# A change to a kernel

A Trainium2 kernel in Tile. Each change is traced through the code before it is run; then its result is given, and at the end why.

## The inputs

The reference program's inputs, by name, type and shape:

~~~text
x: float32 [3125, 256]
src: int32 [53125]
dst: int32 [53125]
edge_attr_3: float32 [53125, 3]
edge_type_8: int32 [53125]
L0_gnn_Wl1: float32 [256, 256]
L0_gnn_Wr1: float32 [256, 256]
L0_gnn_att1: float32 [4, 64]
L0_gnn_b1: float32 [256]
L0_gnn_Wl2: float32 [256, 256]
L0_gnn_Wr2: float32 [256, 256]
L0_gnn_att2: float32 [1, 256]
L0_gnn_b2: float32 [256]
L0_ffn_W_fx: float32 [256, 512]
L0_ffn_b_fx: float32 [512]
L0_ffn_W_x: float32 [256, 512]
L0_ffn_b_x: float32 [512]
L0_ffn_W_slice: float32 [64, 64]
L0_ffn_b_slice: float32 [64]
L0_ffn_W_q: float32 [64, 64]
L0_ffn_W_k: float32 [64, 64]
L0_ffn_W_v: float32 [64, 64]
L0_ffn_W_out: float32 [512, 256]
L0_ffn_b_out: float32 [256]
L0_ffn_temperature: float32 [1, 8, 1, 1]
L1_gnn_weight: float32 [8, 256, 256]
L1_gnn_h_bias: float32 [256]
L1_gnn_loop_weight: float32 [256, 256]
L1_ffn_W_gat: float32 [256, 16]
L1_ffn_att_src: float32 [4, 4]
L1_ffn_att_dst: float32 [4, 4]
L1_ffn_b_gat: float32 [16]
L1_ffn_ln_gamma: float32 [16]
L1_ffn_ln_beta: float32 [16]
L1_ffn_W1: float32 [4, 256, 512]
L1_ffn_b1: float32 [4, 512]
L1_ffn_W2: float32 [4, 512, 256]
L1_ffn_b2: float32 [4, 256]
L1_ffn_edge_index: int32 [2, 65536]
L2_gnn_W1: float32 [256, 256]
L2_gnn_b1: float32 [256]
L2_gnn_W2: float32 [256, 256]
L2_gnn_b2: float32 [256]
L2_ffn_router_w: float32 [32, 256]
L2_ffn_router_b: float32 [32]
L2_ffn_W1: float32 [32, 256, 64]
L2_ffn_b1: float32 [32, 64]
L2_ffn_W2: float32 [32, 64, 256]
L2_ffn_b2: float32 [32, 256]
L3_gnn_W: float32 [256, 256]
L3_gnn_a_src: float32 [8, 32]
L3_gnn_a_dst: float32 [8, 32]
L3_gnn_edge_W: float32 [256, 3]
L3_gnn_edge_b: float32 [256]
L3_gnn_bias: float32 [256]
L3_ffn_Wg: float32 [256, 8]
L3_ffn_bg: float32 [8]
L3_ffn_W1: float32 [8, 256, 1024]
L3_ffn_b1: float32 [8, 1024]
L3_ffn_W2: float32 [8, 1024, 256]
L3_ffn_b2: float32 [8, 256]
~~~

## The kernel

This version passes the check below. Parts that the changes do not touch are left out, as marked.

~~~python
import itertools
import math
from contextlib import ExitStack
from types import SimpleNamespace
import concourse.bass as bass
import concourse.tile as tile
from concourse import mybir
from concourse._compat import with_exitstack
from concourse.masks import make_identity
F32 = mybir.dt.float32
BF16 = mybir.dt.bfloat16
I32 = mybir.dt.int32
# ... lines 13 to 17 left out
P = 128
D = 256
KD = D // P
N = 3125
NT = (N + P - 1) // P
NP = NT * P
# ... lines 24 to 33 left out
def parts(tc, a, k, X, XNT):
    nc = tc.nc
    dram, ident, ident_b, lane, ones = k.dram, k.ident, k.ident_b, k.lane, k.ones
# ... lines 37 to 69 left out
    def layernorm(into=None):
# ... lines 71 to 91 left out
        T = n_edge_tiles(n_edges)
        words = 8 if extra else 2
        TW = -(-T // WG) * WG
        win = keep.tile([1, TW], I32, name=name + "_win")
# ... lines 96 to 110 left out
        nc.vector.tensor_scalar(past, d_i, float(N), None, op0=ALU.is_ge)
# ... lines 112 to 121 left out
        before = sp.tile([P, P], F32, name="before")
# ... lines 123 to 133 left out
        ends = sp.tile([P, NT], F32, name="ends")
# ... lines 135 to 139 left out
        pos = sp.tile([parts, J], F32, name="pos")
        nc.vector.tensor_scalar(pos, w_f, float(NT), DROPPED, op0=ALU.is_ge, op1=ALU.mult)
# ... lines 142 to 148 left out
        pos_i = keep.tile([parts, J], I32, name=name + "_pos")
        nc.vector.tensor_copy(pos_i, pos)
        tile_no = sp.tile([1, TW], F32, name="tile_no")
        nc.gpsimd.iota(tile_no, pattern=[[1, TW]], base=0, channel_multiplier=0,
                       allow_small_or_imprecise_dtypes=True)
# ... lines 154 to 177 left out
        T = n_edge_tiles(dst.shape[0])
# ... lines 179 to 195 left out
        T = n_edge_tiles(P * k.route[0].shape[1])
        rec, pos_i, win = (keep.tile(list(d.shape), d.dtype, name=f"route_{n}")
                           for n, d in zip(("rec0", "pos", "win"), k.route))
# ... lines 199 to 211 left out
    def gather(pool, table, width, idx, name="g"):
        g = pool.tile([P, width], F32, name=name)
        gather.last = nc.gpsimd.indirect_dma_start(out=g, out_offset=None, in_=table,
                                                  in_offset=bass.IndirectOffsetOnAxis(ap=idx, axis=0))
        return g
# ... lines 217 to 297 left out
    def sum_edges(T, rec, win, table, idx_word, acc, width, count=False):
        with tc.tile_pool(name="sg", bufs=6) as sg, tc.tile_pool(name="sw", bufs=3) as sw, \
# ... lines 300 to 316 left out
        at = pool.tile([P, s.shape[1]], F32, name=name + "_at")
# ... lines 318 to 324 left out
        nc.gpsimd.iota(iota_e, pattern=[[0, NT], [1, E]], base=0, channel_multiplier=0,
                       allow_small_or_imprecise_dtypes=True)
# ... lines 327 to 357 left out
    def moe(E, F, gates, w1, b1, w2, b2):
        FC = F // P
        with tc.tile_pool(name="mw", bufs=2) as mw, tc.tile_pool(name="mc", bufs=1) as mc:
# ... lines 361 to 365 left out
            with tc.tile_pool(name="mps", bufs=3, space=PSUM) as mps, tc.tile_pool(name="mh", bufs=2) as mh:
# ... lines 367 to 376 left out
                        ht = mh.tile([P, FC, 512], F32, name="ht")
# ... lines 378 to 391 left out
    def gatv2(wl, wr, att, H, rec, win, T, O):
        C = D // H
        table = dram.tile([NP, H * (C + 1)], F32, name=f"gat{H}")
        with tc.tile_pool(name="gp", bufs=1) as gp:
# ... lines 396 to 400 left out
            M = gp.tile([P, NT, H], F32, name="M")
# ... lines 402 to 456 left out
    def layer_slices():
        H, C, INNER = 8, 64, 512
        PR = H // 2
        with tc.tile_pool(name="sc", bufs=1) as sc, tc.tile_pool(name="sk", bufs=2) as sk:
# ... lines 461 to 484 left out
            with tc.tile_pool(name="tkp", bufs=1, space=PSUM) as tkp, \
                    tc.tile_pool(name="slp", bufs=1, space=PSUM) as slp:
# ... lines 487 to 499 left out
                        fx = sk.tile([P, PR, P + 1], F32, name="fx")
# ... lines 501 to 528 left out
            at = sc.tile([P, PR, C], F32, name="at")
# ... lines 530 to 592 left out
    def layer_rgcn(rec, win, T, deg):
        R = 8
# ... lines 595 to 627 left out
    def gat_gates(gc, O, hg, tmp, rows, iota_e=None):
        H, C = 4, 4
        HC, n = H * C, O.shape[1]
        S = [P, n, HC]
# ... lines 632 to 654 left out
    def layer_gat_moe(rec, win, T):
        H, C = 4, 4
        HC = H * C
# ... lines 658 to 660 left out
        with tc.tile_pool(name="gc", bufs=1) as gc:
# ... lines 662 to 685 left out
            M = gc.tile([P, NT, H], F32, name="M")
# ... lines 687 to 697 left out
    def layer_gcn(rec, win, T, deg):
        with tc.tile_pool(name="nc_", bufs=1) as cp, tc.tile_pool(name="ncw", bufs=2) as cw:
            XN = cp.tile([P, NT, D], F32, name="XN")
# ... lines 701 to 734 left out
    def layer_switch():
        E, H = 32, 64
        PR = E // 2
        with tc.tile_pool(name="wc", bufs=1) as wc:
# ... lines 739 to 764 left out
            with tc.tile_pool(name="wps", bufs=3, space=PSUM) as wps, tc.tile_pool(name="wh", bufs=2) as wh:
                for c, n in CHUNKS:
                    ht = wh.tile([P, PR, 512], F32, name="hts")
# ... lines 768 to 783 left out
    def layer_gat_attr(rec, win, T):
# ... lines 785 to 788 left out
        with tc.tile_pool(name="ac", bufs=1) as ac:
# ... lines 790 to 798 left out
            M = ac.tile([P, NT, H], F32, name="M")
# ... lines 800 to 843 left out
    def layer_moe():
        E = 8
        with tc.tile_pool(name="fc", bufs=1) as fc:
# ... lines 847 to 849 left out
            with tc.tile_pool(name="fps", bufs=2, space=PSUM) as fps:
# ... lines 851 to 857 left out
def general(tc, a, out, k):
    nc = tc.nc
    with tc.tile_pool(name="gconst", bufs=1) as const:
        X = const.tile([P, NT, D], F32, name="X")
        XNT = const.tile([P, KD, NP], F32, name="XNT")
# ... lines 863 to 877 left out
        rec, win, T = f.sort_edges("edges", const, a["src"], a["dst"], 125, main_extra)
# ... lines 879 to 893 left out
EP = 125
EJ = E // EP
# ... lines 896 to 915 left out
TOT = sum(KS)
DC = KS[0] + 3
GD = 20
BATCH = 5
RJ = 512
RQ = N // 25
R1W = 568
R1S = R1W + 16
RC = 16
# ... lines 925 to 930 left out
W1 = D + 1
# ... lines 932 to 935 left out
def gather(nc, out_, table, idx):
    return nc.gpsimd.indirect_dma_start(out=out_, out_offset=None, in_=table, in_offset=index(idx))
def scatter(tc, group, table, idx, in_, **bounds):
    s = tc.nc.gpsimd.indirect_dma_start(out=table, out_offset=index(idx), in_=in_, in_offset=None, **bounds)
    tc.declare_no_dep(s.ins, group=group, reason="each node has a row of its own")
    tc.add_to_no_dep_group(group, s.ins)
def pipeline(tc, seq, bufs, lead, fetch, steps, tail, beside=None, pace=2):
    at = SimpleNamespace(fetched=0, step=0, live=0, tails=[])
    n = len(seq)
    def turn():
        for _ in range(2):
# ... lines 947 to 999 left out
def by_degree(tc, k, pool, psum, name, cls, total, slots, record, table, bad, ranks=None, into=None):
    nc = tc.nc
    R, M = cls.shape[0], cls.shape[1]
    cls_f = pool.tile([P, DC], F32, name="cls_f")
    nc.gpsimd.iota(cls_f, pattern=[[1, DC]], base=0, channel_multiplier=0, allow_small_or_imprecise_dtypes=True)
    before = pool.tile([P, P], F32, name="before")
# ... lines 1006 to 1010 left out
    S = [R, DC, M]
# ... lines 1012 to 1057 left out
        for _ in range(4):
            yield 0
def turned_round(nc, k, pool, psum, rank_i, record, into, first):
    R, M = rank_i.shape[0], rank_i.shape[1]
    part = pool.tile([R, M], I32, name="tr_i")
    V = pool.tile([R, M, 5], F32, name="tr_v")
    low = pool.tile([R, 2, M], F32, name="tr_l")
# ... lines 1065 to 1067 left out
        nc.vector.tensor_single_scalar(part, whole, 255, op=ALU.bitwise_and)
        nc.vector.tensor_copy(V[:, :, 2 * i], part)
        nc.vector.tensor_single_scalar(part, whole, 8, op=ALU.logical_shift_right)
# ... lines 1071 to 1075 left out
    nc.vector.tensor_single_scalar(part, rank_i, 7, op=ALU.logical_shift_right)
    nc.vector.tensor_copy(low[:, 1, :], part)
    yield 0
    B = pool.tile([R, M, P], BF16, name="tr_b")
# ... lines 1080 to 1082 left out
    A = pool.tile([R, M, NT], BF16, name="tr_a")
# ... lines 1084 to 1089 left out
    ps = psum(5 * NT)
# ... lines 1091 to 1094 left out
    vals = pool.tile([P, 5, NT], F32, name="tr_o")
# ... lines 1096 to 1103 left out
        at = pool.tile([P, 1], F32, name="tr_p")
        nc.gpsimd.iota(at, pattern=[[0, 1]], base=g * P, channel_multiplier=1, allow_small_or_imprecise_dtypes=True)
        nc.vector.scalar_tensor_tensor(at, at, float(first), at, op0=ALU.is_ge, op1=ALU.mult)
# ... lines 1107 to 1118 left out
    nc.gpsimd.iota(u, pattern=[[0, RJ // P], [1, P]], base=0, channel_multiplier=0)
# ... lines 1120 to 1122 left out
    nc.vector.tensor_scalar(here, d_i, float(N), None, op0=ALU.is_lt)
# ... lines 1124 to 1149 left out
def prologue(tc, a, k):
    nc, dram, ident, ones = tc.nc, k.dram, k.ident, k.ones
# ... lines 1152 to 1156 left out
    with tc.tile_pool(name="pr", bufs=1) as pr, tc.tile_pool(name="prw", bufs=3) as prw, \
            tc.tile_pool(name="prp", bufs=1, space=PSUM) as prp, \
# ... lines 1159 to 1168 left out
        nc.gpsimd.iota(n_f, pattern=[[P, NT]], base=0, channel_multiplier=1,
                       allow_small_or_imprecise_dtypes=True)
# ... lines 1171 to 1174 left out
        fps = prp.tile([P, P], F32, name="s_ps", bufs=2)[:, :EP]
# ... lines 1176 to 1184 left out
        S = pr.tile([P, NT + 1], F32, name="S")
        nc.vector.memset(S[:, NT:], float(E))
        for b in range(0, NT, BATCH):
            less = prw.tile([P, BATCH, EJ], F32, name="less", bufs=2)
            for i in range(BATCH):
                t = b + i
                rows = prw.tile([P, EJ], I32, name="rows", bufs=6)
# ... lines 1192 to 1204 left out
        real = pr.tile([P, NT], F32, name="real")
        nc.vector.tensor_scalar(real, n_f, float(N), None, op0=ALU.is_lt)
# ... lines 1207 to 1217 left out
        for _ in by_degree(tc, k, pr, lambda n: prp.tile([P, P], F32, name="s_ps", bufs=2)[:, :n], "perm", cls,
# ... lines 1219 to 1231 left out
        at = pr.tile([EP, EJ, 3], F32, name="attr")
# ... lines 1233 to 1244 left out
        ends = pr.tile([EP, EJ], F32, name="ends")
# ... lines 1246 to 1250 left out
        nc.vector.scalar_tensor_tensor(real, deg, 0.5, real, op0=ALU.is_lt, op1=ALU.mult)
# ... lines 1252 to 1264 left out
        for t in range(NT):
# ... lines 1266 to 1271 left out
            xt = prw.tile([P, KD, P], F32, name="xt0")
# ... lines 1273 to 1284 left out
def quick(ctx: ExitStack, tc: tile.TileContext, a: dict, out: bass.AP, k):
    nc, dram, ident, ident_b, ones = tc.nc, k.dram, k.ident, k.ident_b, k.ones
    q = ctx.enter_context(tc.tile_pool(name="q", bufs=1))
    X = q.tile([P, NT, D], F32, name="X")
    XNT = q.tile([P, KD, NP], F32, name="XNT")
    f = parts(tc, a, k, X, XNT)
    PR = q.tile([P, NT, 4], F32, name="PR")
# ... lines 1292 to 1306 left out
    nc.gpsimd.iota(slot, pattern=[[1, KS[0]]], base=0, channel_multiplier=0,
                   allow_small_or_imprecise_dtypes=True)
    zeros = q.tile([P, W1], F32, name="zeros")
# ... lines 1310 to 1313 left out
    def table_of(name, width, rows=NP + 1):
        t = dram.tile([rows, width], F32, name=name)
        nc.sync.dma_start(t[NP : NP + 1, :], zero[:, :width])
        return t
    def batches():
        return [range(b, b + BATCH) for b in range(0, NT, BATCH)]
    def to_columns(pool, psum, x, into):
        ps = psum.tile([P, KD, P], F32, name="tps", bufs=2)
        for c in range(KD):
            nc.tensor.transpose(ps[:, c, :], x[:, c * P : (c + 1) * P], ident)
        nc.scalar.copy(into, ps)
    def norm_pieces(pool, psum, gs, into=None, then=()):
        n = len(gs)
# ... lines 1327 to 1329 left out
        for i, g in enumerate(gs):
            nc.vector.bn_stats(st[:, i, :], X[:, g, :])
        for i, g in enumerate(gs):
# ... lines 1333 to 1338 left out
        def scaled(g):
            i = g - gs[0]
            xns[g] = into[:, g, :] if into is not None else pool.tile([P, D], F32, name="xn")
# ... lines 1342 to 1346 left out
            for c in range(KD):
                nc.tensor.transpose(ps[:, c, :], x[:, c * P : (c + 1) * P], ident)
        def copied(g):
            nc.scalar.copy(XNT[:, :, g * P : (g + 1) * P], pss.pop(g))
        yield from staggered(gs, (scaled, turned, copied) + tuple(then))
# ... lines 1352 to 1374 stand in the diff
        M = NT * len(ohs)
        S = [P, n_exp, M]
        oh = pool.tile(S, F32, name="pl_oh")
        for i, o in enumerate(ohs):
            nc.vector.tensor_copy(oh[:, :, i * NT : (i + 1) * NT], o.rearrange("p t e -> p e t"))
            if real is not None:
                last = oh[:, :, (i + 1) * NT - 1]
                nc.vector.tensor_scalar(last, last, real, None, op0=ALU.mult)
        keep = pool.tile(S, F32, name="pl_keep")
        nc.gpsimd.memset(keep, 1.0)
        nc.gpsimd.memset(keep[:, :, 0:1], 0.0)
        before = pool.tile([P, P], F32, name="pl_before")
        nc.gpsimd.affine_select(out=before, in_=ones, pattern=[[1, P]], compare_op=ALU.is_gt,
                                fill=0.0, base=0, channel_multiplier=-1)
        pre = pool.tile(S, F32, name="pl_pre")
        nc.vector.tensor_tensor_scan(pre.rearrange("p e m -> p (e m)"), keep.rearrange("p e m -> p (e m)"),
                                     oh.rearrange("p e m -> p (e m)"), 0.0, op0=ALU.mult, op1=ALU.add)
        tot = pool.tile([P, n_exp], F32, name="pl_tot")
        nc.vector.tensor_copy(tot, pre[:, :, M - 1])
        cps = psum.tile([P, 2, n_exp], F32, name="pl_ps", bufs=1)
        nc.tensor.matmul(cps[:, 0, :], ones, tot, start=True, stop=True)
        nc.tensor.matmul(cps[:, 1, :], before, tot, start=True, stop=True)
        n_i = pool.tile([P, n_exp], I32, name="pl_ni")
        nc.vector.tensor_scalar_add(n_i, cps[:, 0, :], float(rows - 1))
        nc.vector.tensor_single_scalar(n_i, n_i, rows.bit_length() - 1, op=ALU.logical_shift_right)
        n_f = pool.tile([P, n_exp], F32, name="pl_nf")
        nc.vector.tensor_copy(n_f, n_i)
        ends = pool.tile([P, n_exp], F32, name="pl_ends")
        nc.vector.tensor_tensor_scan(ends, ones[:, :n_exp], n_f, 0.0, op0=ALU.mult, op1=ALU.add)
        base = pool.tile([P, n_exp], F32, name="pl_base")
        nc.vector.tensor_sub(base, ends, n_f)
        nc.vector.tensor_scalar(base, base, float(rows), -1.0, op0=ALU.mult, op1=ALU.add)
        nc.vector.tensor_add(base, base, cps[:, 1, :])
        nc.vector.tensor_add(pre, pre, base[:, :, None].to_broadcast(S))
        nc.vector.tensor_mul(pre, pre, oh)
        pos = pool.tile([P, M], F32, name="pl_pos")
        nc.vector.tensor_reduce(pos, pre.rearrange("p e m -> p m e"), AX.X, ALU.add)
        if real is not None:
            for i in range(NT - 1, M, NT):
                nc.vector.scalar_tensor_tensor(pos[:, i : i + 1], real, -float(T * rows), pos[:, i : i + 1],
                                               op0=ALU.mult, op1=ALU.add)
                nc.vector.tensor_scalar_add(pos[:, i : i + 1], pos[:, i : i + 1], float(T * rows))
        nc.vector.tensor_copy(pos_i, pos)
        TW = -(-T // WG) * WG
        tile_no = pool.tile([1, TW], F32, name="pl_no")
        nc.gpsimd.iota(tile_no, pattern=[[1, TW]], base=0, channel_multiplier=0,
                       allow_small_or_imprecise_dtypes=True)
        past = pool.tile([1, TW, n_exp], F32, name="pl_past")
        nc.vector.tensor_tensor(past, tile_no[:, :, None].to_broadcast([1, TW, n_exp]),
                                ends[0:1, None, :].to_broadcast([1, TW, n_exp]), ALU.is_ge)
        win_f = pool.tile([1, TW], F32, name="pl_winf")
# ... lines 1426 to 1434 stand in the diff
            skip_runtime_bounds_check_because="expert_places holds them below n_exp")[1]
    def in_turns(T, steps, beside=None, pace=None):
        with tc.manual_schedule():
            for s in range(T + max(d for _, d in steps)):
                for step, d in steps[::-1]:
                    if 0 <= s - d < T:
                        step(s - d)
                if beside:
                    for _ in range(pace(s)):
                        next(beside, None)
            if beside:
                for _ in beside:
                    pass
# ... lines 1448 to 1451 left out
    def weigh(pool, psum, g, L, H, tiles, own=0, exps=None):
# ... lines 1453 to 1478 left out
        per = 2 if len(todo) > 6 else 1
# ... lines 1480 to 1498 left out
    def gat(H, table, own_rows, att, fixed, expo, gp, mp, sp, psum, opened, finish, beside=None, ranked=0):
# ... lines 1500 to 1539 left out
    def plain_sum(table, idx, gp, psum, start, tail, beside=None):
# ... lines 1541 to 1556 left out
    TILES, at = [], 0
# ... lines 1558 to 1569 left out
    with tc.tile_pool(name="ep", bufs=1) as pool:
        NJ = max(n for _, n, _ in TILES)
        firsts = pool.tile([P, GD, NJ], F32, name="ep_first")
        for g, (w, _, _) in enumerate(TILES):
            nc.gpsimd.iota(firsts[:, g, :], pattern=[[w, NJ]], base=w, channel_multiplier=0,
                           allow_small_or_imprecise_dtypes=True)
        j_f = pool.tile([P, 1], F32, name="ep_j")
        nc.gpsimd.iota(j_f, pattern=[[0, 1]], base=0, channel_multiplier=1, allow_small_or_imprecise_dtypes=True)
# ... lines 1578 to 1583 left out
    def edge_places(pool):
        src = pool.tile([P, TOT], I32, name="ep_s")
        nc.vector.tensor_copy(src, recs_i[:, :, 0])
        part = pool.tile([P, TOT], I32, name="ep_p")
# ... lines 1588 to 1591 left out
        for g, (w, _, _) in enumerate(TILES):
# ... lines 1593 to 1599 left out
    def edge_columns(wp, pool):
        W = pool.tile([P, TB, 2, P], F32, name="em_w")
        nc.vector.memset(W, 512.0)
        for g, (w, n, at) in enumerate(TILES):
            e = w * KS[g]
            full, rest = P // w, P % w * KS[g]
            rows = slots_of(g).rearrange("(s m) -> s m", s=2)
# ... lines 1607 to 1613 left out
        nc.gpsimd.iota(columns, pattern=[[1, 256]], base=0, channel_multiplier=0,
                       allow_small_or_imprecise_dtypes=True)
# ... lines 1616 to 1623 left out
    def one_hots(pool, cols, columns, g):
        w, n, at = TILES[g]
        e, z = w * KS[g], w * NT
        part = pool.tile([e, n, P], BF16, name="em_p")
# ... lines 1628 to 1633 left out
    def edge_blocks(psum, g, part, block, A):
        w, n, _ = TILES[g]
        z = w * NT
        per = 512 // z
# ... lines 1638 to 1659 left out
    def route_lists(pool, psum):
# ... lines 1661 to 1669 left out
        at = keys[:, :P].bitcast(mybir.dt.uint32)
# ... lines 1671 to 1676 left out
        base = keys[:, 3 * P : 3 * P + 1]
        nc.gpsimd.iota(base, pattern=[[0, 1]], base=1, channel_multiplier=R1S, allow_small_or_imprecise_dtypes=True)
        nc.vector.tensor_scalar(at_f[:, :RQ], at_f[:, :RQ], base, None, op0=ALU.add)
        yield 0
        ps = psum.tile([P, W1], F32, name="lr", bufs=2)[:RQ, : 2 * P]
# ... lines 1682 to 1687 left out
    def route_pieces(pool):
        pieces = pool.tile([RQ, 2, P], I32, name="rp_at")
        nc.sync.dma_start(pieces, pieces_d)
        G = pool.tile([RQ, P, RC], F32, name="rp_g")
# ... lines 1692 to 1694 left out
    def route_merge(pool, psum, pieces, G):
        Gi = G.bitcast(I32)
        S = [RQ, P, RC]
# ... lines 1698 to 1717 left out
        ps = psum(2)
        nc.tensor.matmul(ps, ones, count, start=True, stop=True)
# ... lines 1720 to 1724 left out
        nc.gpsimd.iota(local, pattern=[[0, 1]], base=2 - 3400 + 24, channel_multiplier=25,
                       allow_small_or_imprecise_dtypes=True)
        t_i = pool.tile(S, I32, name="rm_t")
        u = pool.tile(S, I32, name="rm_u")
        nc.gpsimd.iota(u, pattern=[[RC, P], [1, RC]], base=0, channel_multiplier=0)
# ... lines 1730 to 1754 left out
        low = pool.tile([RQ, 26], I32, name="rm_low")
# ... lines 1756 to 1760 left out
        for i in range(4):
            part = G[:, i * P // 4 : (i + 1) * P // 4, :].rearrange("q p c -> q (p c)")
# ... lines 1763 to 1765 left out
        at = pool.tile([RQ, 32], mybir.dt.uint32, name="rm_at")
# ... lines 1767 to 1772 left out
        base = pool.tile([P, 1], F32, name="rm_base")
        nc.gpsimd.iota(base, pattern=[[0, 1]], base=1, channel_multiplier=R2W, allow_small_or_imprecise_dtypes=True)
        nc.vector.tensor_scalar(at_f, at_f, base[:RQ, :], None, op0=ALU.add)
        ids = pool.tile([P, 25], F32, name="rm_ids")
        nc.gpsimd.iota(ids, pattern=[[1, 25]], base=0, channel_multiplier=25, allow_small_or_imprecise_dtypes=True)
# ... lines 1778 to 1788 left out
        ps = psum(5)
        nc.tensor.matmul(ps, ones, bad, start=True, stop=True)
# ... lines 1791 to 1798 left out
    with tc.tile_pool(name="gg", bufs=gbufs) as gp, tc.tile_pool(name="gm", bufs=3) as mp, \
            tc.tile_pool(name="gs", bufs=3) as sp, tc.tile_pool(name="gw", bufs=1) as wp, \
# ... lines 1801 to 1813 left out
        def own_rows1(g):
            o, K = OFF[g], KS[g]
            gather(nc, recs[:, o : o + K, :].rearrange("p k w -> p (k w)"), k.rec_d, begins[:, g : g + 1])
            R = sp.tile([P, RR], F32, name="R", bufs=5)
# ... lines 1818 to 1825 left out
        def finish1(g, acc, den):
# ... lines 1827 to 1837 left out
            ht = sp.tile([P, KD, P], F32, name="ht")
# ... lines 1839 to 1849 left out
        gat(4, k.T1, own_rows1, att1, fixed, expo, gp, mp, sp, psum, opened1, finish1, ranked=1)
# ... lines 1851 to 1856 left out
        def own_rows2(g):
            R = sp.tile([P, 2, W1], F32, name="R", bufs=5)
# ... lines 1859 to 1869 left out
        for _ in lists:
# ... lines 1871 to 1874 left out
    with tc.tile_pool(name="rt", bufs=1) as rt_pool:
# ... lines 1876 to 1880 left out
        H, C, INNER = 8, 64, 512
        PP = H // 2
        with tc.tile_pool(name="sc", bufs=1) as sc:
# ... lines 1884 to 1904 left out
            with tc.tile_pool(name="tkp", bufs=1, space=PSUM) as tkp, tc.tile_pool(name="sk", bufs=2) as sk:
# ... lines 1906 to 1909 left out
                for c0, n in CHUNKS:
# ... lines 1911 to 1917 left out
                    for i in range(n // P):
# ... lines 1919 to 1930 left out
                        fps = tkp.tile([P, INNER], F32, name="fx_ps", bufs=2)
                        f.node_matmul(fps, t, wfx, slice(0, INNER))
                        fx = fxs[t % 2]
# ... lines 1934 to 1939 left out
                        rows = P if t < NT - 1 else LAST
# ... lines 1941 to 1951 left out
            at = sc.tile([P, PP, C], F32, name="at")
# ... lines 1953 to 2005 left out
            with tc.tile_pool(name="sop", bufs=2, space=PSUM) as sop, tc.tile_pool(name="sk", bufs=2) as sk:
# ... lines 2007 to 2049 left out
        HC = H * C
# ... lines 2051 to 2053 left out
        nc.gpsimd.iota(place, pattern=[[1, NT]], base=0, channel_multiplier=NT)
        with tc.tile_pool(name="rg", bufs=12) as gp, tc.tile_pool(name="rs", bufs=2) as sp, \
# ... lines 2056 to 2066 left out
            def tail(g, acc):
# ... lines 2068 to 2072 left out
                gs = range(g - BATCH + 1, g + 1)
# ... lines 2074 to 2103 left out
    def gates_by_slots(gc, gp, sp, beside, pieces):
        rows = gate_rows(gc)
# ... lines 2106 to 2109 left out
        at = gc.tile([P, NT], I32, name="own_at")
# ... lines 2111 to 2113 left out
        nc.gpsimd.iota(iota_c, pattern=[[0, BATCH], [1, C]], base=0, channel_multiplier=0,
                       allow_small_or_imprecise_dtypes=True)
# ... lines 2116 to 2160 left out
    def gates_by_tiles(gc):
        rows = gate_rows(gc)
        rec, win, T = f.sort_edges("route", gc, *(a["L1_ffn_edge_index"][i] for i in range(2)), P, None)
# ... lines 2164 to 2169 left out
        M = gc.tile([P, NT, H], F32, name="M")
# ... lines 2171 to 2189 left out
    def beside_gates(pool, wp, psum):
        EX, F = 4, 512
        FC = F // P
        b1_sb = wp.tile([P, EX, FC], F32, name="x_b1")
        nc.sync.dma_start(b1_sb, a["L1_ffn_b1"].rearrange("e (f p) -> p e f", p=P))
        ws, hts, os_, ys, hots, As = {}, {}, {}, {}, {}, {}
        units = [(e, c0, n) for e in range(EX) for c0, n in CHUNKS]
        def load(e):
# ... lines 2198 to 2204 left out
        def hidden(u):
            e, c0, n = units[u]
            ht = hts[u] = pool.tile([P, FC, 512], F32, name="x_h")
            for f_ in range(FC):
                ps = psum.tile([P, 512], F32, name="x_ps", bufs=2)
                for c in range(KD):
                    nc.tensor.matmul(ps[:, :n], ws[e][0][:, c, f_ * P : (f_ + 1) * P], XNT[:, c, c0 : c0 + n],
                                     start=(c == 0), stop=(c == KD - 1))
                nc.scalar.activation(ht[:, f_, :n], ps[:, :n], AF.Gelu, bias=b1_sb[:, e, f_ : f_ + 1])
                yield 0
        def back(u):
            e, c0, n = units[u]
            ht = hts.pop(u)
            for i in range(0, n // P, 2):
# ... lines 2219 to 2221 left out
                for j in range(z):
                    for f_ in range(FC):
                        nc.tensor.matmul(ps[:, j, :], ht[:, f_, (i + j) * P : (i + j + 1) * P], ws[e][1][:, f_, :],
                                         start=(f_ == 0), stop=(f_ == FC - 1))
                    yield 0
        def biased(u):
            y = ys[u] = pool.tile([P, 4, D], F32, name="x_y")
            for i, z, ps in os_.pop(u):
                nc.vector.tensor_add(y[:, i : i + z, :], ps[:, :z, :],
                                     ws[units[u][0]][2][:, None, :].to_broadcast([P, z, D]))
        def store(u):
# ... lines 2233 to 2239 stand in the diff
                load(i // len(CHUNKS) + 1)
            if 0 <= i - 2 < U:
                biased(i - 2)
            if i < GD:
                hots[i] = one_hots(pool, cols, columns, i)
# ... lines 2245 to 2249 left out
            work = [hidden(i)] if i < U else []
            if 0 <= i - 1 < U:
                work.append(back(i - 1))
            for _ in itertools.chain(*work):
                next(products, None)
            for _ in products:
                pass
            if 0 <= i - 3 < U:
# ... lines 2258 to 2267 stand in the diff
                tc.tile_pool(name="gr", bufs=2) as sp, tc.tile_pool(name="gx", bufs=2) as xp, \
                tc.tile_pool(name="gxp", bufs=1, space=PSUM) as psum:
            gates_by_slots(gc, gp, sp, beside_gates(xp, gc, psum), 4 * len(CHUNKS) + 3)
    with c2.Else():
        with tc.tile_pool(name="gc", bufs=1) as gc:
            gates_by_tiles(gc)
        with tc.tile_pool(name="gc", bufs=1) as gc, tc.tile_pool(name="gx", bufs=2) as xp, \
                tc.tile_pool(name="gxp", bufs=1, space=PSUM) as psum:
            for _ in beside_gates(xp, gc, psum):
                pass
    held.close()
    with tc.tile_pool(name="ge", bufs=1) as gc, tc.tile_pool(name="gy", bufs=4) as gp:
# ... lines 2280 to 2284 left out
            for e in range(4):
                nc.vector.scalar_tensor_tensor(X[:, g, :], y[:, e, :], gates[:, g, e : e + 1], X[:, g, :],
                                               op0=ALU.mult, op1=ALU.add)
    xnp = ctx.enter_context(tc.tile_pool(name="xnp", bufs=1))
    XNH = xnp.tile([P, NT, D + 8], F32, name="XN")
    XN = XNH[:, :, :D]
    lgs = xnp.tile([P, NT, SWE], F32, name="lgs")
    sw_pos = xnp.tile([P, NT], I32, name="sw_pos")
    rs = dram.tile([SWE, SWH + 1, D + 1], F32, name="rs")
    nc.sync.dma_start(rs[:, :SWH, :D], a["L2_ffn_W2"])
    nc.sync.dma_start(rs[:, SWH, :D], a["L2_ffn_b2"])
    nc.sync.dma_start(rs[:, :SWH, D], a["L2_ffn_b1"])
    nc.sync.dma_start(rs[:, SWH, D], zero[0:1, :SWE])
    with tc.tile_pool(name="ng", bufs=3) as gp, tc.tile_pool(name="ns", bufs=3) as sp, \
            tc.tile_pool(name="nw", bufs=1) as wp, tc.tile_pool(name="nps", bufs=1, space=PSUM) as psum:
        rw = f.kxn(a["L2_ffn_router_w"], SWE, wp, "rws")
        rb = f.row(a["L2_ffn_router_b"], SWE, wp, "rbs")
# ... lines 2302 to 2311 left out
        nc.vector.tensor_scalar(z, recs_i[:, o:, 0], float(-NP), None, op0=ALU.add)
        nc.vector.tensor_mul(z, z, live[:, o:])
        zi = wp.tile([P, TOT - o], I32, name="z_i")
        nc.vector.tensor_scalar(zi, z, float(NP), None, op0=ALU.add)
        F12 = XNT.rearrange("p k n -> p (k n)").bitcast(BF16).rearrange("p (b s d) -> p b s d", s=2, d=D)
        F3_ = wp.tile([P, NT, D], BF16, name="F3")
        def edge_sum(table, tail):
            for gs in batches():
                b = slice(gs[0], gs[-1] + 1)
                F = sp.tile([P, BATCH, D], F32, name="F", bufs=2)
# ... lines 2322 to 2326 left out
            def gathered():
                for g in range(GD, NT):
                    for c, n in chunks(g):
                        t = gp.tile([P, C4, D], F32, name="gt", bufs=3)
                        for i in range(n):
                            k_ = OFF[g] - OFF[GD] + c + i
                            gather(nc, t[:, i, :], table, zi[:, k_ : k_ + 1])
                        part = sp.tile([P, D], F32, name="g_part", bufs=2)
# ... lines 2335 to 2339 left out
            def products(g):
                A = gp.tile([P, NT, P], BF16, name="adj_g")
# ... lines 2342 to 2376 left out
        for gs in batches():
# ... lines 2378 to 2381 left out
        def tail1(g, acc):
# ... lines 2383 to 2385 left out
            h = sp.tile([P, D], F32, name="h", bufs=2 * BATCH)
# ... lines 2387 to 2391 left out
            if i < BATCH - 1:
                return
            hs, gs = st.hs, range(g - BATCH + 1, g + 1)
            r = f.root(sp, st.ss, [P, BATCH], 1e-12, "nrm")
            yield 0
            for i, g_ in enumerate(gs):
                nc.vector.tensor_scalar(hs[i], hs[i], r[:, i : i + 1], None, op0=ALU.mult)
                ht = sp.tile([P, KD, P], F32, name="ht")
                to_columns(sp, psum, hs[i], ht)
                yield 0
                to_table(1, g_, ht)
            nc.sync.dma_start(tables[1][gs[0] * P : (gs[-1] + 1) * P, :].rearrange("(t p) d -> p t d", p=P),
                              own[:, gs[0] : gs[-1] + 1, :])
# ... lines 2405 to 2407 left out
        def tail2(g, acc):
            nc.vector.tensor_add(X[:, g, :], X[:, g, :], b2)
            nc.vector.tensor_add(X[:, g, :], X[:, g, :], XN[:, g, :])
            nc.vector.scalar_tensor_tensor(X[:, g, :], acc, dinv[:, g : g + 1], X[:, g, :],
                                           op0=ALU.mult, op1=ALU.add)
            if g % BATCH == BATCH - 1:
                gs = range(g - BATCH + 1, g + 1)
                yield 0
                mv, r = norm_stats(nc, f, sp, [X[:, g_, :] for g_ in gs], "ln")
                for i, g_ in enumerate(gs):
                    nc.vector.tensor_scalar(XN[:, g_, :], X[:, g_, :], mv[:, i, 0:1], r[:, i : i + 1],
                                            op0=ALU.subtract, op1=ALU.mult)
                    ht = sp.tile([P, KD, P], F32, name="ht")
                    to_columns(sp, psum, XN[:, g_, :], ht)
                    ps = psum.tile([P, D], F32, name="c_ps", bufs=2)
                    for c in range(KD):
                        nc.tensor.matmul(ps[:, :SWE], ht[:, c, :], rw[:, c, :], start=(c == 0), stop=(c == KD - 1))
# ... lines 2425 to 2439 stand in the diff
        FOUR = 4
        ld, xt, ht, ys = {}, {}, {}, {}
        regs = {}
        def load(j):
            if j % WG == 0:
                regs["e"] = experts_at(win, j, SWE)
# ... lines 2446 to 2453 stand in the diff
            w2 = ww.tile([SWH + 1, D + 1], F32, name="w2")
            nc.sync.dma_start(w2, rs[bass.ds(e, 1), :, :].rearrange("a p d -> p (a d)"))
            ld[j] += [w1, w2]
        def turn_rows(j):
            xt[j] = wx.tile([P, KD, P], F32, name="xt")
            ps = wps.tile([P, KD, P], F32, name="wt_ps")
            for c in range(KD):
                nc.tensor.transpose(ps[:, c, :], ld[j][0][:, c * P : (c + 1) * P], ident)
            nc.scalar.copy(xt[j], ps)
        def hidden(j):
            ps = wps.tile([SWH, P], F32, name="wh_ps")
            for c in range(KD):
                nc.tensor.matmul(ps, ld[j][1][:, c, :], xt[j][:, c, :], start=(c == 0), stop=(c == KD - 1))
            xt.pop(j)
            ht[j] = hts[j % 3]
            nc.scalar.activation(ht[j][:SWH, :], ps, AF.Relu, bias=ld[j][2][:SWH, D:])
        def given_back(j):
            if j % FOUR == 0:
                ys["t"] = wx.tile([P, FOUR, D], F32, name="ys")
            ps = wps.tile([P, D], F32, name="wo_ps")
            nc.tensor.matmul(ps, ht.pop(j), ld.pop(j)[2][:, :D], start=True, stop=True)
            nc.vector.tensor_scalar_max(ys["t"][:, j % FOUR, :], ps, 0.0)
# ... lines 2476 to 2482 stand in the diff
    def in_thirds(x, into):
        for t in into[:2]:
            nc.scalar.copy(t, x)
            nc.vector.tensor_sub(x, x, t)
        nc.scalar.copy(into[2], x)
    TA = dram.tile([NP, WA], F32, name="TA")
    lg3 = xnp.tile([P, NT, E3], F32, name="lg3")
    b1t = dram.tile([E3, P, FC3], F32, name="b1t")
    b1l = xnp.tile([P, E3, FC3], F32, name="b1l")
# ... lines 2492 to 2494 left out
    with tc.tile_pool(name="ag", bufs=abufs) as gp, tc.tile_pool(name="am", bufs=2) as mp, \
# ... lines 2496 to 2500 left out
        wg = f.kxn(a["L3_ffn_Wg"], E3, wp, "wg3")
        bg = f.row(a["L3_ffn_bg"], E3, wp, "bg3")
# ... lines 2503 to 2513 left out
        ew_d = dram.tile([30, D], BF16, name="ew_d")
# ... lines 2515 to 2524 left out
            left = sp.tile([P, 160, 3], F32, name="left", bufs=1)[:, :n, :]
# ... lines 2526 to 2589 left out
        def enc(g, c, n, last):
# ... lines 2591 to 2595 left out
            for s in range(0, n, 2):
                z = min(2, n - s)
                e_ps = es[g, c + s] = psum.tile([P, 2, D], F32, name="e_ps", bufs=4)
                nc.tensor.matmul(e_ps[:, :z, :].rearrange("p s d -> p (s d)"), att,
                                 EW[: att.shape[0], s : s + z, :].rearrange("p s d -> p (s d)"),
# ... lines 2601 to 2612 left out
        def gate(g):
            ps = logits[g] = small[:, P + g * E3 : P + (g + 1) * E3]
            f.node_matmul(ps, g, wg, slice(0, E3))
        def gated(g):
            nc.vector.tensor_add(lg3[:, g, :], logits.pop(g), bg)
        def tail(g):
# ... lines 2619 to 2625 left out
            h = sp.tile([P, D], F32, name="h")
            nc.vector.tensor_mul(h.rearrange("p (h c) -> p h c", h=H), acc.rearrange("p (h c) -> p h c", h=H),
                                 den[:, :, None].to_broadcast([P, H, C]))
            nc.vector.tensor_add(X[:, g, :], X[:, g, :], bias)
            nc.vector.tensor_add(X[:, g, :], X[:, g, :], h)
# ... lines 2631 to 2636 stand in the diff
            for j in range(i):
                ready[2 - j](*seq[i - 1 - j])
        def enc_ahead(g, c, n, last):
            i = seq.index((g, c, n, last))
            for j, r in enumerate(ready):
# ... lines 2642 to 2645 left out
    with tc.tile_pool(name="fc", bufs=1) as fc, tc.tile_pool(name="fw", bufs=2) as fw, \
            tc.tile_pool(name="fx", bufs=2) as fx, tc.tile_pool(name="fps", bufs=2, space=PSUM) as fps:
        iota_e = f.places(fc, E3)
        lane_p = fc.tile([P, 1], F32, name="lane_p")
        nc.gpsimd.iota(lane_p, pattern=[[0, 1]], base=0, channel_multiplier=1, allow_small_or_imprecise_dtypes=True)
        ms_, ohs = [], []
        for i in range(2):
            m_ = fc.tile([P, NT], F32, name=f"top{i}")
            nc.vector.tensor_reduce(m_, lg3, AX.X, ALU.max)
            o = f.first_of(fc, lg3, m_, iota_e, E3, f"top{i}_oh")
# ... lines 2656 to 2659 left out
        pos = fc.tile([P, 2 * NT], I32, name="top_pos")
        real = fc.tile([P, 1], F32, name="real")
        nc.vector.tensor_scalar(real, lane_p, float(LAST), None, op0=ALU.is_lt)
        win, ends = expert_places(fc, fps, ohs, E3, R3, T3, pos, real)
        more = fc.tile([1, len(REST3)], I32, name="more")
        for i, (t, _) in enumerate(REST3):
# ... lines 2666 to 2695 stand in the diff
            nc.sync.dma_start(b1, b1t[e, :, :].rearrange("a p f -> p (a f)"))
            w2 = fw.tile([P, FC3, D], F32, name="w2", bufs=3)
            nc.sync.dma_start(w2, a["L3_ffn_W2"][e, :, :].rearrange("a (f p) d -> p (a f) d", p=P))
            b2 = fx.tile([P, D], F32, name="b2t", bufs=3)
            nc.sync.dma_start(b2, a["L3_ffn_b2"][e, :].to_broadcast([P, D]))
            ld[j] = xq, w1, b1, w2, b2
        def turn_rows3(j):
            xt[j] = fx.tile([P, KD, R3], F32, name="xt")
            ps = fps.tile([P, KD, R3], F32, name="ft_ps", bufs=1)
            for c in range(KD):
# ... lines 2706 to 2713 stand in the diff
                ps = fps.tile([P, 2, R3], F32, name="fh_ps", bufs=3)
                for i in range(2):
                    for c in range(KD):
                        nc.tensor.matmul(ps[:, i, :], ld[j][1][:, c, (f_ + i) * P : (f_ + i + 1) * P], xt[j][:, c, :],
                                         start=(c == 0), stop=(c == KD - 1))
                for i in range(2):
                    nc.scalar.activation(ht[j][:, f_ + i, :], ps[:, i, :], AF.Gelu, bias=ld[j][2][:, f_ + i : f_ + i + 1])
            xt.pop(j)
        def given_back3(j):
            _, _, _, w2, b2 = ld.pop(j)
            h = ht.pop(j)
            ys[j] = fx.tile([P, 2, D], F32, name="ys", bufs=3)
            ps = fps.tile([P, 2, D], F32, name="fo_ps")
            for i in range(2):
                for f_ in range(FC3):
                    nc.tensor.matmul(ps[:, i, :], h[:, f_, i * P : (i + 1) * P], w2[:, f_, :],
                                     start=(f_ == 0), stop=(f_ == FC3 - 1))
# ... lines 2731 to 2737 stand in the diff
        mark = fc.tile([1, 1], F32, name="mark")
        steps3 = ((load3, 0), (turn_rows3, 1), (hidden3, 2), (send(1), 3), (send(0), 3), (given_back3, 3))
        rest = [nc.values_load(more[0:1, i : i + 1], min_val=0, max_val=1) for i in range(len(REST3))]
        in_turns(REST3[0][0], steps3)
        for v, (t, n) in zip(rest, REST3):
            with tc.If(v == 1):
                in_turns(n, [(lambda j, step=step, t=t: step(t + j), d) for step, d in steps3])
        for b, gs in enumerate(batches()):
            y = fx.tile([P, 2, BATCH, D], F32, name="y", bufs=2)
            for i, engine in enumerate((nc.sync, nc.scalar)):
                r = i * NP + gs[0] * P
                engine.dma_start(y[:, i, :, :], top_out[r : r + BATCH * P, :].rearrange("(t p) d -> p t d", p=P))
            for g in gs:
                for i in range(2):
                    nc.vector.scalar_tensor_tensor(X[:, g, :], y[:, i, g - gs[0], :], gate[:, i, g : g + 1],
                                                   X[:, g, :], op0=ALU.mult, op1=ALU.add)
                scatter(tc, "out", out, pid(g), X[:, g, :], bounds_check=N - 1, oob_is_err=False)
@with_exitstack
def tile_network(ctx: ExitStack, tc: tile.TileContext, a: dict, out: bass.AP):
    nc = tc.nc
    const = ctx.enter_context(tc.tile_pool(name="const", bufs=1))
    k = SimpleNamespace(dram=ctx.enter_context(tc.tile_pool(name="dram", bufs=1, space=DRAM)))
# ... lines 2760 to 2763 left out
    k.lane = const.tile([P, P], F32, name="lane")
    nc.gpsimd.iota(k.lane, pattern=[[1, P]], base=0, channel_multiplier=0,
                   allow_small_or_imprecise_dtypes=True)
# ... lines 2767 to 2771 left out
    v = nc.values_load(k.flag[0:1, 0:1], min_val=0, max_val=1)
    with tc.If(v == 0) as c:
# ... lines 2774 to 2806 left out
~~~

## The check

Each version is built for the chip and then run in the instruction-level simulator with its race detector on. The run must end, and the outputs must be finite and agree with the reference within bounds. A version can fail by a data race, a semaphore race, a deadlock, NaN or inf, wrong values, a read of memory that it has not written, or a refusal by the build. The simulator fills memory that was never written with NaN and refuses most reads of bytes that still belong to an earlier tile. Tile gives a tile its slot at its first write; tiles of one tag take their slots in the order in which the code first writes them, while other ready work may be reordered; a deadlock over slots is found when the kernel is built. The race detector takes semaphore waits and drains, with what follows from them, as order. Queue order serves between TensorE's matmuls and transposes, except in the row-tile case below; on another engine it does not order a compute instruction's write after an earlier compute instruction's read, whatever the distance. It also counts as data races, when nothing orders them, two engines on one PSUM bank and 32-partition quadrant, reads included; two matmuls from different row tiles of one tiling mode into one bank and quadrant; and two Pool instructions in which different Q7 cores both read or both write the same 16 partitions, the cores being counted from each operand's start partition. A wait on an engine's compute instruction covers its earlier compute instructions. Most reads of SBUF or PSUM bytes last written under another tensor's name are refused, padding included.

## Change 1, to the kernel above

~~~diff
--- before.py
+++ after.py
@@ -1352,23 +1352,15 @@
     def normed(pool, psum, gs, into=None):
         for _ in norm_pieces(pool, psum, gs, into):
             pass
-    def token_table(name, choices, n_exp, rows, width):
-        T = (choices * NP + n_exp * (rows - 1)) // rows
-        return T, dram.tile([T * rows, width], F32, name=name)
-    def cleared(tin):
-        r = tin.shape[0] // P
-        for i in range(0, r, 8):
-            n = min(8, r - i)
-            nc.sync.dma_start(tin[i * P : (i + n) * P, :].rearrange("(r p) d -> p r d", p=P),
-                              zeros[:, None, : tin.shape[1]].to_broadcast([P, n, tin.shape[1]]))
-            yield 0
-    SWE, SWH = 32, 64
-    sw_T, sw_in = token_table("sw_in", 1, SWE, P, D)
+    SWE, SWH, SWM = 32, 64, 48
+    sw_T = (NP + SWE * (P - 1)) // P
+    sw_xn = dram.tile([NP, D], F32, name="sw_xn")
     sw_out = dram.tile([sw_T * P, D], F32, name="sw_out")
     E3, F3, R3 = 8, 1024, 2 * P
     FC3 = F3 // P
     OUTSIDE = 8192
-    T3, top_in = token_table("top_in", 2, E3, R3, W1)
+    T3 = (2 * NP + E3 * (R3 - 1)) // R3
+    top_xn = dram.tile([NP, D], F32, name="top_xn")
     REST3 = [(28, 2), (30, 2)]
     top_out = dram.tile([2 * NP, D], F32, name="top_out")
     def expert_places(pool, psum, ohs, n_exp, rows, T, pos_i, real=None):
@@ -1426,9 +1418,36 @@
         nc.vector.tensor_reduce(win_f, past, AX.X, ALU.add)
         win = pool.tile([1, TW], I32, name="pl_win")
         nc.vector.tensor_scalar_min(win, win_f, float(n_exp - 1))
-        if real is not None:
-            return win, ends
-        return win
+        return win, ends
+    def slots_back(pool, psum, pos_i, M, n):
+        part = pool.tile([P, M], I32, name="sb_i")
+        low = pool.tile([P, 2, M], F32, name="sb_l")
+        nc.vector.tensor_single_scalar(part, pos_i, P - 1, op=ALU.bitwise_and)
+        nc.vector.tensor_copy(low[:, 0, :], part)
+        nc.vector.tensor_single_scalar(part, pos_i, 7, op=ALU.logical_shift_right)
+        nc.vector.tensor_copy(low[:, 1, :], part)
+        lane_p = pool.tile([P, 1], F32, name="sb_p")
+        nc.gpsimd.iota(lane_p, pattern=[[0, 1]], base=0, channel_multiplier=1, allow_small_or_imprecise_dtypes=True)
+        B = pool.tile([P, NT, P], BF16, name="sb_b", bufs=2)
+        A = pool.tile([P, NT, 3, n], BF16, name="sb_a", bufs=2)
+        ps = psum.tile([P, 3 * n], F32, name="sb_ps", bufs=1)
+        for o in range(0, M, NT):
+            if o:
+                B = pool.tile([P, NT, P], BF16, name="sb_b", bufs=2)
+                A = pool.tile([P, NT, 3, n], BF16, name="sb_a", bufs=2)
+            S = [P, NT, n]
+            nc.vector.tensor_tensor(A[:, :, 0, :], k.lane[:, None, :n].to_broadcast(S),
+                                    low[:, 1, o : o + NT, None].to_broadcast(S), ALU.is_equal)
+            nc.vector.tensor_tensor(B, k.lane[:, None, :].to_broadcast([P, NT, P]),
+                                    low[:, 0, o : o + NT, None].to_broadcast([P, NT, P]), ALU.is_equal)
+            nc.scalar.activation(A[:, :, 1, :], A[:, :, 0, :], AF.Copy, scale=lane_p)
+            nc.vector.tensor_mul(A[:, :, 2, :], A[:, :, 0, :], k.lane[:, o : o + NT, None].to_broadcast(S))
+            for j in range(NT):
+                nc.tensor.matmul(ps, B[:, j, :], A[:, j, :, :].rearrange("p i b -> p (i b)"),
+                                 start=(o + j == 0), stop=(o + j == M - 1))
+        vals = pool.tile([P, 3, n], F32, name="sb_v")
+        nc.vector.tensor_copy(vals.rearrange("p i b -> p (i b)"), ps)
+        return vals
     def experts_at(win, t, n_exp):
         return nc.values_load_multi_w_load_instructions(
             win[0:1, t : t + WG], engines=[nc.sync.engine], min_val=0, max_val=n_exp - 1,
@@ -2233,7 +2252,6 @@
             e, c0, n = units[u]
             nc.sync.dma_start(each_d[e, c0 : c0 + n, :].rearrange("(i p) d -> p i d", p=P), ys.pop(u)[:, : n // P, :])
         load(0)
-        clear = itertools.chain(cleared(sw_in), cleared(top_in))
         U = len(units)
         for i in range(U + 3):
             if i % len(CHUNKS) == 2 and i // len(CHUNKS) + 1 < EX:
@@ -2258,10 +2276,7 @@
                 store(i - 3)
             if 0 <= g - 1 < GD:
                 nc.sync.dma_start(adj[g - 1], As.pop(g - 1).rearrange("p b j -> p (b j)"))
-            next(clear, None)
             yield 0
-        for _ in clear:
-            pass
     v = nc.values_load(k.flag2[0:1, 0:1], min_val=0, max_val=1)
     with tc.If(v == 0) as c2:
         with tc.tile_pool(name="gc", bufs=1) as gc, tc.tile_pool(name="gq", bufs=6) as gp, \
@@ -2425,15 +2440,20 @@
                     nc.vector.tensor_add(lgs[:, g_, :], ps[:, :SWE], rb)
                     if i % 2:
                         yield 0
+                nc.sync.dma_start(sw_xn[gs[0] * P : (gs[-1] + 1) * P, :].rearrange("(t p) d -> p t d", p=P),
+                                  XN[:, gs[0] : gs[-1] + 1, :])
         edge_sum(tables[1], tail2)
     with tc.tile_pool(name="wc", bufs=1) as wc, tc.tile_pool(name="ww", bufs=6) as ww, \
             tc.tile_pool(name="wx", bufs=3) as wx, tc.tile_pool(name="wps", bufs=2, space=PSUM) as wps:
         best = wc.tile([P, NT], F32, name="bests")
         nc.vector.tensor_reduce(best, lgs, AX.X, ALU.max)
         pick = f.first_of(wc, lgs, best, f.places(wc, SWE), SWE, "picks")
-        win = expert_places(wc, wps, [pick], SWE, P, sw_T, sw_pos)
-        for g in range(NT):
-            scatter(tc, "sw_in", sw_in, sw_pos[:, g : g + 1], XN[:, g, :])
+        win, ends = expert_places(wc, wps, [pick], SWE, P, sw_T, sw_pos)
+        more = wc.tile([1, 1], I32, name="sw_more")
+        nc.vector.tensor_scalar(more, ends[0:1, SWE - 1 :], float(SWM), None, op0=ALU.is_gt)
+        vals = slots_back(wc, wps, sw_pos, NT, sw_T)
+        row_i = wc.tile([P, sw_T], I32, name="sw_row")
+        nc.vector.scalar_tensor_tensor(row_i, vals[:, 2, :], float(P), vals[:, 1, :], op0=ALU.mult, op1=ALU.add)
         hts = [wc.tile([SWH + 1, P], F32, name=f"hts{i}") for i in range(3)]
         for h in hts:
             nc.vector.memset(h[SWH : SWH + 1, :], 1.0)
@@ -2446,8 +2466,8 @@
             e = regs["e"][j % WG]
             if j % FOUR == 0:
                 xq = wx.tile([P, FOUR, D], F32, name="xq")
-                nc.scalar.dma_start(xq, sw_in[j * P : (j + FOUR) * P, :].rearrange("(i p) d -> p i d", p=P))
                 for i in range(FOUR):
+                    gather(nc, xq[:, i, :], sw_xn, row_i[:, j + i : j + i + 1])
                     ld[j + i] = [xq[:, i, :]]
             w1 = ww.tile([P, KD, SWH], F32, name="w1")
             nc.sync.dma_start(w1, a["L2_ffn_W1"][bass.ds(e, 1), :, :].rearrange("a (k p) h -> p (a k) h", p=P))
@@ -2476,7 +2496,11 @@
             if j % FOUR == FOUR - 1:
                 nc.sync.dma_start(sw_out[(j - FOUR + 1) * P : (j + 1) * P, :].rearrange("(i p) d -> p i d", p=P),
                                   ys["t"])
-        in_turns(sw_T, ((load, 0), (turn_rows, 3), (hidden, 4), (given_back, 5)))
+        steps = ((load, 0), (turn_rows, 3), (hidden, 4), (given_back, 5))
+        v = nc.values_load(more[0:1, 0:1], min_val=0, max_val=1)
+        in_turns(SWM, steps)
+        with tc.If(v == 1):
+            in_turns(sw_T - SWM, [(lambda j, step=step: step(SWM + j), d) for step, d in steps])
     H, C = 8, 32
     WA = D + H
     SE, S1 = 8, 32
@@ -2631,6 +2655,8 @@
             if g % BATCH == BATCH - 1:
                 yield 0
                 yield from norm_pieces(sp, turns, range(g - BATCH + 1, g + 1), XN, (gate, gated))
+                b = slice(g - BATCH + 1, g + 1)
+                nc.sync.dma_start(top_xn[b.start * P : b.stop * P, :].rearrange("(t p) d -> p t d", p=P), XN[:, b, :])
         ready = (attrs_copied, attrs_turned, attrs)
         seq = all_chunks()
         for i in range(1, 3):
@@ -2666,30 +2692,30 @@
             nc.vector.tensor_scalar(more[:, i : i + 1], ends[0:1, E3 - 1 :], float(t), None, op0=ALU.is_gt)
         for i in range(2):
             nc.sync.dma_start(top_out[i * NP + N : (i + 1) * NP, :], zeros[: NP - N, :D])
-        node = fc.tile([P, NT], F32, name="node")
-        nc.gpsimd.iota(node, pattern=[[P, NT]], base=-OUTSIDE, channel_multiplier=1,
-                       allow_small_or_imprecise_dtypes=True)
-        nc.vector.tensor_copy(XNH[:, :, D], node)
-        for i in range(2 * NT):
-            g = i % NT
-            scatter(tc, "top_in", top_in, pos[:, i : i + 1], XNH[:, g, :W1],
-                    bounds_check=T3 * R3 - 1, oob_is_err=False)
-            if i < NT:
-                nc.vector.tensor_scalar_add(XNH[:, g, D:W1], node[:, g : g + 1], float(NP))
+        vals = slots_back(fc, fps, pos, 2 * NT, 2 * T3)
+        away = fc.tile([P, 2 * T3], F32, name="away")
+        nc.vector.tensor_scalar(away, vals[:, 0, :], -float(OUTSIDE), float(OUTSIDE), op0=ALU.mult, op1=ALU.add)
+        nc.vector.scalar_tensor_tensor(vals[:, 1, :], vals[:, 2, :], float(P), vals[:, 1, :], op0=ALU.mult, op1=ALU.add)
+        into = fc.tile([P, 2 * T3], I32, name="into")
+        nc.vector.tensor_add(into, vals[:, 1, :], away)
+        nc.vector.tensor_scalar(away, vals[:, 2, :], float(NT), -float(NP), op0=ALU.is_ge, op1=ALU.mult)
+        row_i = fc.tile([P, 2 * T3], I32, name="row_i")
+        nc.vector.tensor_add(row_i, vals[:, 1, :], away)
         gate = fc.tile([P, 2, NT], F32, name="gate")
         nc.vector.tensor_sub(gate[:, 1, :], ms_[1], ms_[0])
         nc.scalar.activation(gate[:, 1, :], gate[:, 1, :], AF.Exp)
         nc.vector.tensor_scalar_add(gate[:, 0, :], gate[:, 1, :], 1.0)
         nc.vector.reciprocal(gate[:, 0, :], gate[:, 0, :])
         nc.vector.tensor_mul(gate[:, 1, :], gate[:, 1, :], gate[:, 0, :])
-        ld, xt, ht, ys, to = {}, {}, {}, {}, {}
+        ld, xt, ht, ys = {}, {}, {}, {}
         regs = {}
         def load3(j):
             if j % WG == 0 or "e" not in regs:
                 regs["e"] = experts_at(win, j - j % WG, E3)
             e = bass.ds(regs["e"][j % WG], 1)
-            xq = fx.tile([P, 2, W1], F32, name="xq")
-            nc.scalar.dma_start(xq, top_in[j * R3 : (j + 1) * R3, :].rearrange("(i p) d -> p i d", p=P))
+            xq = fx.tile([P, 2, D], F32, name="xq")
+            for i in range(2):
+                gather(nc, xq[:, i, :], top_xn, row_i[:, 2 * j + i : 2 * j + i + 1])
             w1 = fw.tile([P, KD, F3], F32, name="w1")
             nc.sync.dma_start(w1, a["L3_ffn_W1"][e, :, :].rearrange("a (k p) h -> p (a k) h", p=P))
             b1 = fx.tile([P, FC3], F32, name="b1t", bufs=3)
@@ -2706,8 +2732,6 @@
                 for i in range(2):
                     nc.tensor.transpose(ps[:, c, i * P : (i + 1) * P], ld[j][0][:, i, c * P : (c + 1) * P], ident)
             nc.vector.tensor_copy(xt[j], ps)
-            to[j] = fx.tile([P, 2], I32, name="to", bufs=4)
-            nc.vector.tensor_scalar(to[j], ld[j][0][:, :, D], float(OUTSIDE), None, op0=ALU.add)
         def hidden3(j):
             ht[j] = fx.tile([P, FC3, R3], F32, name="ht")
             for f_ in range(0, FC3, 2):
@@ -2731,7 +2755,7 @@
             nc.vector.tensor_add(ys[j], ps, b2[:, None, :].to_broadcast([P, 2, D]))
         def send(i):
             def step(j):
-                scatter(tc, "top_out", top_out, to[j][:, i : i + 1], ys[j][:, i, :],
+                scatter(tc, "top_out", top_out, into[:, 2 * j + i : 2 * j + i + 1], ys[j][:, i, :],
                         bounds_check=2 * NP - 1, oob_is_err=False)
                 nc.gpsimd.memset(mark, 0.0)
             return step
~~~

### Trace

1. Inventory, in diff order.
 - Hunk 1 drops `token_table` and `cleared`, sets `SWM = 48`, and adds DRAM tiles `sw_xn` and `top_xn` of `[3200, 256]`.
 - Hunk 2 makes `expert_places` always return `win, ends`. It adds `slots_back` with SBUF tags `sb_i, sb_l, sb_p, sb_b, sb_a, sb_v` and PSUM tag `sb_ps`.
 - Hunks 3 and 4 remove the `clear` generator from the work beside the gates.
 - Hunk 5 stores XN into `sw_xn` in `tail2`, then computes `more`, `vals` and `row_i`.
 - Hunks 6 and 7 gather `xq` per tile and split the loop at 48 with an If.
 - Hunk 8 stores XN into `top_xn`.
 - Hunk 9 replaces the top_in scatters with `slots_back` and with `away, into, row_i`. `xq` becomes `[P, 2, D]`.
 - Hunks 10 and 11 drop the `to` tiles and scatter through `into`.

2. Constants. NT = 25 and NP = 3200. sw_T = (3200 + 32*127)//128 = 7264//128 = 56. T3 = (6400 + 8*255)//256 = 8440//256 = 32. Both equal what the removed formula gave. The slot blocks are n = 56 and n = 2*T3 = 64.

3. Does `slots_back` invert the placement? The matmul sums over token lanes `B[p,j,m] * A[p,j,i,b]`, with m = pos & 127 and b = pos >> 7. i = 0 gives occupancy, i = 1 the lane (at most 127) and i = 2 the group o+j (at most 49). All are exact in BF16, and each slot has at most one token. First trip: o=0, j=0 with start. Middle: j=24, then o=25, j=0 without start. Last: o=25, j=24 with stop. One group owns one bank of 3*64*4 = 768 bytes, so `first_mm` clears nobody else's partial sum. Values come out right.

4. What happens to padding tokens in layer 3? Unreal rows get pos = T3*256 = 8192, and 8192 >> 7 = 64 lies outside lanes 0..63, so no slot holds them. Empty slots give `away` = 8192, above the scatter bound 6399, so they are dropped. Occupied slots give into = 128*(o+j) + lane, that is, choice*3200 + node. `row_i` subtracts 3200 when the group is at least 25, so it stays in 0..3199. Empty slots gather row 0. No index leaves its table.

5. Who writes the gathered rows? `tail2` stores five batches of 640 rows to `sw_xn`, all 3200 rows, through the same tile name that `gather` reads. The store to `top_xn` follows `norm_pieces` for the same b, with groups 0 to 24 covered in fives. XN is written by Vector, and Tile records the dependencies on both XN and the DRAM tile. The removed `cleared` zeros have no reader left, since `sw_in` and `top_in` are gone.

6. The split loop. `ends` counts tiles, so `more` = (ends[31] > 48). First trip in the If: j = 48, and 48 % 4 = 0 allocates `xq` for 48..51. Middle: j = 51 stores `sw_out` rows for 48..51. Last: j = 55, 55 % 4 = 3, stores 52..55. WG is not printed. If 48 were not a multiple of it, `regs["e"]` from outside would still hold that group. When the branch is skipped, no token has a position past 48*128, so those unwritten rows have no token pointing at them.

7. PSUM. In `wps`: pl_ps 1 + sb_ps 1 + wt_ps 2 + wh_ps 2 + wo_ps 2 = 8 banks. In `fps`: pl_ps 1 + sb_ps 1 + ft_ps 1 + fh_ps 3 + fo_ps 2 = 8 banks. Both fill the eight banks exactly and fit.

8. Operand legality. `activation(..., AF.Copy, scale=lane_p)` takes a `[P,1]` F32 scale. The Vector reads of `vals` are all SBUF, and the PSUM bank is read by one `tensor_copy`. Pool touches no PSUM. The I32 outputs hold exact integers.

9. SBUF in layer 3, where `slots_back` uses pool `fc` while `fw`, `fx`, `xnp` and `q` are open. Bytes per partition:
 - q: X 25*256*4 = 25600; XNT 2*3200*4 = 25600. Sum 51200.
 - xnp: XNH 25*264*4 = 26400, lgs 3200, lg3 800, b1l 256, sw_pos 100. Sum 30756, running 81956.
 - fw: w1 8192*2 = 16384; w2 8192*3 = 24576. Running 122916.
 - fx: xq 2048*2, xt 2048*2, ht 8192*2, ys 2048*3, b1t 32*3, b2t 1024*3, y 10240*2. Sum 54368, running 177284.
 - fc, new: sb_b 25*128*2 = 6400, twice 12800; sb_a 25*3*64*2 = 9600, twice 19200; sb_i 200, sb_l 400, sb_p 4, sb_v 768, away, into and row_i 256 each. Sum 34140, running 211424.
 - fc, already there: pl_oh, pl_keep and pl_pre 8*50*4 = 1600 each, pl_before 512, pl_past at least 32*8*4 = 1024, pl_pos 200, top_pos 200, gate 200, top0 and top1 200. Sum 7136, running 218560.
 - outer: lane 512 and zeros 1028, running 220100, before padding, identities, ones, the record tiles of `q` and the one-hots.

10. The limit. The Trainium skill's SBUF page gives 224 KiB active minus 16 KiB of descriptor scratch, about 208 KiB = 212992 bytes. The printed part alone passes that by 7108 bytes. Could the version before fit? 220100 - 34140 = 185960, plus small items such as node and the slightly wider xq, leaves room for the hidden tiles. So no contradiction arises with the passing version.

11. Could the space be shared in time? `sb_b` and `sb_a` are dead before the expert loop, but they are tags of `fc`, which stays open with `fw` and `fx` through the final loop. Slots belong to a tag within its pool, so w1, w2 and ht cannot take them. X and XNT sit in `q`, entered on ctx, and are not released. The switch phase is lighter: its `ww` tiles are 512 and 1028 bytes with six slots, and xq takes 4096*3, so layer 3 is where the sum breaks.

12. Weighing. Values, indices, banks, ordering and the If split all trace clean. The space sum in layer 3 exceeds the usable partition by about 7 KB on printed tiles alone, and unprinted tiles only add to it. A build failure comes before any simulated fault. The forecast is a refusal for lack of SBUF space; the remaining doubt is the exact limit and how the builder lays out pools.

Verdict before the run: the build refuses it (chance of passing: 14 in 100).

### Result

The version was refused by the build.

~~~text
ValueError: Not enough space for pool "fx" with 53.09375 kb per partition, max_allocated=0 in MemoryType.SB. There was 24.15625 kb per partition left
  Pool allocated at kernel.py:2673
  line 2828, in kernel: tile_network(tc, aps, out)
~~~

## Trying a fix

Steps 9 to 11 found it: "fx" asks for step 9's 54368 bytes, the message's 53.09375 kb; 24.15625 kb are left, 29632 bytes short. Step 9's `sb_b` and `sb_a` hold 32000. Scratch must close before "fw" and "fx" open, rather than stay in "fc".

~~~diff
--- before.py
+++ after.py
@@ -2670,6 +2670,6 @@
             enc(g, c, n, last)
         pipeline(tc, seq, abufs, 6, fetch, (enc_ahead, score), tail)
-    with tc.tile_pool(name="fc", bufs=1) as fc, tc.tile_pool(name="fw", bufs=2) as fw, \
-            tc.tile_pool(name="fx", bufs=2) as fx, tc.tile_pool(name="fps", bufs=2, space=PSUM) as fps:
+    with tc.tile_pool(name="fc", bufs=1) as fc, tc.tile_pool(name="fps", bufs=2, space=PSUM) as fps, \
+            ExitStack() as late:
         iota_e = f.places(fc, E3)
         lane_p = fc.tile([P, 1], F32, name="lane_p")
@@ -2693,13 +2693,17 @@
         for i in range(2):
             nc.sync.dma_start(top_out[i * NP + N : (i + 1) * NP, :], zeros[: NP - N, :D])
-        vals = slots_back(fc, fps, pos, 2 * NT, 2 * T3)
-        away = fc.tile([P, 2 * T3], F32, name="away")
-        nc.vector.tensor_scalar(away, vals[:, 0, :], -float(OUTSIDE), float(OUTSIDE), op0=ALU.mult, op1=ALU.add)
-        nc.vector.scalar_tensor_tensor(vals[:, 1, :], vals[:, 2, :], float(P), vals[:, 1, :], op0=ALU.mult, op1=ALU.add)
         into = fc.tile([P, 2 * T3], I32, name="into")
-        nc.vector.tensor_add(into, vals[:, 1, :], away)
-        nc.vector.tensor_scalar(away, vals[:, 2, :], float(NT), -float(NP), op0=ALU.is_ge, op1=ALU.mult)
         row_i = fc.tile([P, 2 * T3], I32, name="row_i")
-        nc.vector.tensor_add(row_i, vals[:, 1, :], away)
+        with tc.tile_pool(name="fb", bufs=1) as fb:
+            vals = slots_back(fb, fps, pos, 2 * NT, 2 * T3)
+            away = fb.tile([P, 2 * T3], F32, name="away")
+            nc.vector.tensor_scalar(away, vals[:, 0, :], -float(OUTSIDE), float(OUTSIDE), op0=ALU.mult, op1=ALU.add)
+            nc.vector.scalar_tensor_tensor(vals[:, 1, :], vals[:, 2, :], float(P), vals[:, 1, :],
+                                           op0=ALU.mult, op1=ALU.add)
+            nc.vector.tensor_add(into, vals[:, 1, :], away)
+            nc.vector.tensor_scalar(away, vals[:, 2, :], float(NT), -float(NP), op0=ALU.is_ge, op1=ALU.mult)
+            nc.vector.tensor_add(row_i, vals[:, 1, :], away)
+        fw = late.enter_context(tc.tile_pool(name="fw", bufs=2))
+        fx = late.enter_context(tc.tile_pool(name="fx", bufs=2))
         gate = fc.tile([P, 2, NT], F32, name="gate")
         nc.vector.tensor_sub(gate[:, 1, :], ms_[1], ms_[0])
~~~

Moving the `slots_back` tiles and `away` out of "fc" takes at least 33600 bytes off it, against a shortfall of 29632, so "fx" should fit with about 4 kb over. The later pool "fw" may reuse the scratch once Tile's waits release it. The left-out lines before the block likely use only "fc". The remaining risk is a fault that the refusal hid, such as a race in the split loop or the gathers. Chance of passing: 77 in 100.

The patched version passed the check.

The run confirms that moved scratch lets every pool fit; the patched version was not run on a chip. The patch cures the fault for the check and keeps the change. It gives up overlap: first loads into "fw" wait where they reuse scratch. "Scratch must close" is too strong: one group per round in `for o in range(0, M, NT)` would save 30720 bytes, more than the 29632 missing, though that was not run. The guess about left-out lines held.

## Why change 1 failed

All pools open at once must fit the partition, and each tag whose tiles are not placed with `offset=`, as here, counts its tile times `bufs`, dead or alive; the message's size for "fx" equals the sum counted so, and the tile shapes are in the code. Before the change layer 3 scattered rows straight from `XNH`, held anyway in `xnp`, and added only the small tile `node` to `fc`. No second fault showed.

On a chip. The build refuses this version, so no program exists and nothing reaches a chip.

The trace in hindsight. The forecast of a refusal was right. Steps 9 to 11 decided it, and their sums hold when recounted. If the limit is the 212992 bytes of step 10, the true shortfall exceeds its 7108 by padding and by tiles that step 9 did not count, a few of them printed, such as `PR` and `pl_tot`. Step 11 holds for tags of `fc`; the patched version shares the space by giving the scratch a pool that closes first. In step 3 the 768 bytes are the tile's; its bank has 2 KiB. Step 6 rested on unseen lines: the value of `WG` and the reader of `sw_out`. The failing version ran none of the values, gathers or the If split; the patched version passed with them, though the output does not show whether a branch under `v == 1` was taken.

To carry over. When a change adds tiles to a pool that stays open beside other pools, multiply each new tag by its `bufs` and sum every open pool at the widest call, here the one with `2 * T3` blocks.
